# A change to a kernel

A Trainium2 kernel in raw Bass. Each change is traced through the code before it is run; then its result is given, and at the end why.

## The inputs

From the reference program:

~~~python
kernel_name = 'mk_decoder_preln_d1_seqx_r4_af5c03'
~~~

The reference program's inputs, by name, type and shape:

~~~text
x: float32 [8, 256, 512]
ctx_2048: float32 [8, 256, 512]
L0_attn_Wq: float32 [512, 512]
L0_attn_Wkv: float32 [512, 512]
L0_attn_Wo: float32 [512, 512]
L0_attn_bo: float32 [512]
L0_xattn_ssm_kernel: float32 [32, 512]
L0_xattn_D: float32 [32]
L0_ffn_gate_w: float32 [64, 512]
L0_ffn_e_bias: float32 [64]
L0_ffn_w1: float32 [64, 256, 512]
L0_ffn_w2: float32 [64, 512, 256]
L0_ffn_shared_up_w: float32 [1024, 512]
L0_ffn_shared_down_w: float32 [512, 1024]
~~~

## The kernel

This version passes the check below. Parts that the changes do not touch are left out, as marked.

~~~python
import numpy as np
from contextlib import ExitStack
import concourse.bass as bass
from concourse import mybir
P = 128
B, S, D = 8, 256, 512
T = B * S
NT = T // P
DC = D // P
H, KVH, HD = 16, 8, 32
NEG = -1e9
WIN, GLOB = 128, 64
# ... lines 13 to 15 left out
SH, SD = 32, 8
NPAIR = 36
E, K, NG, TKG, CAP, I = 64, 6, 8, 4, 128, 256
SHD = 1024
# ... lines 20 to 27 stand in the diff
        for name, bank in names:
            assert name not in self.at, name
# ... lines 30 to 32 left out
        self.after = [a + times * b for a, b in zip(before, per)]
    def bank(self, name):
        return self.at[name][0]
    def free(self, name, i=0):
        bank, n = self.at[name]
        return (self.before[bank] + n + 1) + i * self.per[bank]
    def drained(self, name, i=0):
        return self.free(name, i) + 1
    def all_drained(self, bank):
        return self.after[bank] + 1
    def filled(self, name, i=0):
        bank, n = self.at[name]
        return (self.before[bank] + n + 1) + i * self.per[bank]
def program(nc, a, out):
    f32, u32 = mybir.dt.float32, mybir.dt.uint32
    ALU, ACT, AX = mybir.AluOpType, mybir.ActivationFunctionType, mybir.AxisListType
    V, G, A, TE = nc.vector, nc.gpsimd, nc.scalar, nc.tensor
    ds = bass.ds
    toep = nc.dram_tensor("toeplitz_rows", (SH, P + D), f32, kind="Internal").ap()
    xrows = nc.dram_tensor("token_rows", (ROWS, XW), f32, kind="Internal").ap()
    ctx = ExitStack()
    with ctx:
        def sb(name, shape, dt=f32):
            return ctx.enter_context(nc.sbuf_tensor(name, shape, dt))
        def sem(name):
            return ctx.enter_context(nc.semaphore(name))
        X = sb("residual", [P, NT, D])
        QT2 = sb("features_T", [P, DC, T])
        x3T = QT2
        ident = sb("ident", [P, P])
        stats1 = sb("stats1", [P, 4, 6])
        meanvar1 = sb("meanvar1", [P, 4, 2])
        rstd1 = sb("rstd1", [P, 4])
        stats = sb("stats", [P, NT, 6])
        meanvar = sb("meanvar", [P, NT, 2])
        rstd = sb("rstd", [P, NT])
        minus_half = sb("minus_half", [P, NT])
# ... lines 70 to 77 left out
        tile_rows = sb("tile_rows", [P, 2])
        begun_mark = sb("begun_mark", [P, 1])
        AREA = 34400
        arena = sb("arena", [P, AREA])
        place = [0]
        def carve(shape, at=None, rows=P):
            n = int(np.prod(shape))
            if at is not None:
                place[0] = at
            v = arena[0:rows, place[0]:place[0] + n]
            place[0] += n
            assert place[0] <= AREA, place[0]
            if len(shape) > 1:
                names = "abcde"[:len(shape)]
                v = v.rearrange(f"p ({' '.join(names)}) -> p {' '.join(names)}",
                                **{c: s for c, s in zip(names, shape)})
            return v
# ... lines 95 to 97 left out
        bo = carve([D])
        rope = carve([2, 2, HD])
        bias = carve([KVH, QB, P])
        xln = carve([4, D])
        xl2 = xln
# ... lines 103 to 114 left out
        msum = carve([PAIRS, DC, 2])
        vmean = carve([2, 4, B])
# ... lines 117 to 122 stand in the diff
        oT = carve([4, 2 * QB * 64])
        mean_out = xln[:, 0, :]
        NTR = 4
        tring = carve([NTR, D], at=0)
        cring = carve([NTR, DC * B, 12])
        O2 = carve([DC, B, S])
        kvb = carve([NTR, DC * B, NPAIR], at=11904)
# ... lines 130 to 137 stand in the diff
        sdT = carve([SHD // P, D])
        gwT = carve([DC, E])
# ... lines 140 to 146 stand in the diff
        t3 = carve([NT, E])
        t4 = carve([NT, E])
# ... lines 149 to 156 left out
        key = carve([T // 2])
# ... lines 158 to 162 left out
        hid = carve([2, SHD // P, D], at=0)
        UE, NY = 8, 4
        GROUP = 2 * UE
# ... lines 166 to 177 left out
        ps = ctx.enter_context(nc.psum_tensor("ps", [P, NBANK, 512], f32))
        full = [sem(f"bank{k}_filled") for k in range(NBANK)]
        empt = [sem(f"bank{k}_drained") for k in range(NBANK)]
        w_loaded = sem("attention_weights_loaded")
        tables_loaded = sem("rope_bias_wo_loaded")
        tile_loaded = [sem(f"x_tile{u}_loaded") for u in range(4)]
        x_loaded = sem("x_loaded")
# ... lines 185 to 192 left out
        bo_added = sem("bo_added")
# ... lines 194 to 204 left out
        head_loaded = [sem(f"head_slot{k}_loaded") for k in range(NTR)]
        kv_ready = sem("kv_products_ready")
        qx_ready = sem("q_cyclic_ready")
        ffnw_loaded = sem("ffn_weights_loaded")
        conv_filled = [sem(f"head_slot{k}_multiplied") for k in range(NTR)]
# ... lines 210 to 216 stand in the diff
        x3_written = [sem(f"x3_slot{k}_written") for k in range(NX)]
        score_ready = sem("exp_logits_ready")
# ... lines 219 to 236 left out
        upper_written = sem("upper_result_rows_begun")
# ... lines 238 to 282 left out
        for part in ("xT", "qk", "kqT"):
# ... lines 284 to 286 left out
        for i in range(PAIRS):
            names = []
            pair_fills(i)
# ... lines 290 to 298 stand in the diff
        for c in range(2):
            names += [(("up", c, j), j % 4) for j in range(SHD // P)]
            names += [(("dn", c, j), 4 + j) for j in range(4)]
        names += [(("idxT",), 0)]
        FS = Fills(FC.after, names)
# ... lines 304 to 314 stand in the diff
            load(wq, "wq", w_loaded)
            load(wkv, "wkv", w_loaded)
# ... lines 317 to 322 left out
            for s in (*empt, *conv_used, *conv_filled, *y_filled, *y_ready, hsq_ready):
                sp.sem_inc(s, 1)
            sp.sem_inc(scatter_landed, 5)
            sp.sem_inc(conv_done, 2)
# ... lines 327 to 335 stand in the diff
            sp.dma_start(xrows[T:ROWS, D:XW], zeros[:, 0:E]).then_inc(zero_written, 16)
            sp.wait_ge(pad_ready, 1)
            sp.dma_start(toep[:], kpad[:]).then_inc(toep_written, 16)
            sp.wait_ge(full[FA1.bank(("vmid",))], FA1.filled(("vmid",)))
            sp.wait_ge(toep_written, 16)
            toep_v = bass.AP(toep.tensor, 1, [[P + D, SH], [1, P], [1, D]])
            with sp.Fori(0, SH // NTR) as i:
                for s in range(NTR):
                    sp.wait_ge(conv_filled[s], i + 1)
                    sp.wait_ge(toep_written, 16)
                    sp.dma_start(tring[:, s:s + 1, :], toep_v[ds(i * NTR + s, 1), :, :].rearrange("h p d -> p h d"))\
# ... lines 347 to 359 stand in the diff
                if s == 6:
# ... lines 361 to 367 stand in the diff
                load_expert(s, 0)
            with sp.Fori(1, E // UE) as i:
                for s in range(UE):
                    sp.wait_ge(scatter_begun, i * UE + (s - AHEAD + 1))
                    load_expert(s, i)
            sp.wait_ge(added, 16 * (E + len(TILE_LINKS)))
        @block.gpsimd
        def _(pool):
            G.memset(ident[:], 0.0)
            G.memset(minus_half[:], -0.5)
# ... lines 378 to 384 stand in the diff
            def ln1_rstd(i):
                for k, u in enumerate((slice(0, 2), slice(2, 4)) if i == 0 else (slice(0, 4),)):
                    pool.wait_ge(stats_ready, i + 1 + (k if i == 0 else 1))
# ... lines 388 to 395 stand in the diff
                        pool.wait_ge(empt[F.bank((f, m))], F.drained((f, m), n))
                    G.tensor_tensor(roped[:, m, :], by_cos[:, m, :], by_sin[:, m, :], ALU.add).then_inc(rope_ready, 1)
# ... lines 398 to 427 left out
            def pair_products(s, i):
# ... lines 429 to 432 left out
                rows = kvb[:, s, :, :].rearrange("p m (u n) -> p m u n", u=4)
# ... lines 434 to 444 left out
            def half_sums(s, i):
                pool.wait_ge(conv_used[s], i + 2)
                pv = prodb[:, s % 2, 2 * B:, :, :].rearrange("p m j k -> p (m j) k")
                G.tensor_tensor(halfsum[:, s % 2].rearrange("p m j k -> p (m j) k"), pv[:, :, 0:4], pv[:, :, 4:8],
                                ALU.add).then_inc(half_ready, 1)
            pair_products(0, 0)
            pair_products(1, 0)
# ... lines 452 to 476 stand in the diff
            for c in range(2):
                for j in range(SHD // P):
                    pool.wait_ge(empt[FS.bank(("up", c, j))], FS.drained(("up", c, j)))
# ... lines 480 to 494 left out
            G.tensor_tensor(W, W, cnt.unsqueeze(2).broadcast_to((P, NT, E)), ALU.mult)
# ... lines 496 to 502 stand in the diff
            def gather(s):
# ... lines 504 to 523 left out
            last = E // GROUP - 1
# ... lines 525 to 529 left out
            def group(j, more):
                tiles = 0
# ... lines 532 to 546 left out
        def _(act):
            def load(dst, name, s):
                act.dma_start(dst, a[name]).then_inc(s, 16)
            def evacuate(fills, name, i, dst, src, scale=None):
                bank = fills.bank(name)
                act.wait_ge(full[bank], fills.filled(name, i))
                kw = {} if scale is None else {"scale": scale}
                A.activation(dst, src, ACT.Copy, **kw).then_inc(empt[bank], 1)
            def quad(bank, rows=P):
                return ps[0:rows, bank, :].rearrange("p (c t) -> p c t", c=4)
# ... lines 557 to 578 left out
            def tokens_T(F, n):
                for u in range(4):
                    name = ("xT", u)
                    src = quad(F.bank(name))
                    if u == 2:
                        act.wait_ge(full[F.bank(name)], F.filled(name, n))
                        A.activation(xlnT[:, :, 1, 64:P], src[:, :, 0:64], ACT.Copy)
                        A.activation(xlnT[:, :, 1, 0:64], src[:, :, 64:P], ACT.Copy).then_inc(empt[F.bank(name)], 1)
                    else:
                        evacuate(F, name, n, xlnT[:, :, {0: 0, 1: 2, 3: 3}[u], :], src)
# ... lines 589 to 634 left out
            act.wait_ge(empt[FQ.bank(name)], FQ.drained(name))
# ... lines 636 to 638 left out
            load(ebias, "ebias", ffnw_loaded)
# ... lines 640 to 668 stand in the diff
                    evacuate(FE, ("xgT", s), i, xgT[:, s % 2, :, :], quad(FE.bank(("xgT", s))))
# ... lines 670 to 682 left out
        def _(dve):
# ... lines 684 to 723 left out
            def value_means(F, n):
                bank = F.bank(("vmean",))
                dve.wait_ge(full[bank], F.filled(("vmean",), n))
                V.tensor_scalar(vmean, ps[:, bank, 0:2 * B].rearrange("p (c b) -> p c b", c=2).unsqueeze(2)
                                .broadcast_to((P, 2, 4, B)), 1.0 / S, None, ALU.mult).then_inc(empt[bank], 1)
            def first_rows(F, n, j):
                bank = F.bank(("first", j))
# ... lines 731 to 737 stand in the diff
                bank = F.bank(("first", j))
                dve.wait_ge(empt[bank], F.drained(("first", j), n))
# ... lines 740 to 746 stand in the diff
                    dve.wait_ge(bo_added, i + 1)
# ... lines 748 to 772 stand in the diff
                    V.drain()
                    V.tensor_scalar(rstd1[:, first:end], meanvar1[:, first:end, 1], EPS, None, ALU.add)\
                     .then_inc(stats_ready, 1)
            def ln1(i):
# ... lines 777 to 783 stand in the diff
                V.drain()
                V.tensor_reduce(asum, xln, axis=AX.X, op=ALU.add, apply_absolute_value=True).then_inc(asum_ready, 1)
# ... lines 786 to 829 left out
            def attention(F, n, i, more):
# ... lines 831 to 867 left out
                else:
# ... lines 869 to 889 left out
                    project(F, "end", 1, i)
# ... lines 891 to 897 stand in the diff
                for t in range(first, end):
                    V.bn_aggr(meanvar[:, t, :], stats[:, t, :])
                V.drain()
                V.tensor_scalar(rstd[:, first:end], meanvar[:, first:end, 1], EPS, None, ALU.add).then_inc(stats2_ready, 1)
# ... lines 902 to 926 left out
            def head_products(s, i):
# ... lines 928 to 944 left out
                V.tensor_tensor(view(pr, 18, (32, 2 * M), (8, 2), (1, 2)), view(y, 3, (32, 2 * M), (1, 2), (16, 2)),
                                view(q, 0, (4, 2 * M), (0, 2), (1, 2)), ALU.mult).then_inc(conv_used[s], 1)
            def head_sums(s, i):
                dve.wait_ge(conv_used[s], i + 2)
                o = O2.rearrange("p l b s -> p (l b) s")[:, :, ds((i * NTR + s) * SD, SD)]
# ... lines 950 to 1013 stand in the diff
            V.drain()
# ... lines 1015 to 1175 left out
        def _(pe):
            def fill(fills, name, i=0):
                bank = fills.bank(name)
                pe.wait_ge(empt[bank], fills.free(name, i))
                return bank
# ... lines 1181 to 1189 left out
            def product(out_ap, pairs):
                for n, (lhsT, rhs) in enumerate(pairs):
                    ins = TE.matmul(out_ap, lhsT, rhs, start=(n == 0), stop=(n == len(pairs) - 1))
                return ins
            def keep_clock(bank, count):
                for k in range(count):
                    TE.matmul(ps[:, bank, :], ident[:], zeros[:], start=True, stop=True)
# ... lines 1197 to 1341 left out
            qk_T_out(FA0, 0)
# ... lines 1343 to 1358 stand in the diff
                        pe.wait_ge(empt[k], FQ.all_drained(k))
# ... lines 1360 to 1362 left out
                for c in range(DC):
                    ins = TE.transpose(ps[:, bank, c * P:(c + 1) * P], xl2[:, t % 4, c * P:(c + 1) * P], ident[:])
# ... lines 1365 to 1419 stand in the diff
                bank = fill(FC, ("selT", q))
                for k in range(4):
                    ins = TE.transpose(ps[:, bank, k * P:(k + 1) * P],
                                       sel[:, 4 * q + k, :, :].rearrange("p h e -> p (h e)"), ident[:])
# ... lines 1424 to 1434 stand in the diff
                for c in range(DC):
                    ins = TE.transpose(ps[:, bank, c * P:(c + 1) * P], xg[:, s, c * P:(c + 1) * P], ident[:])
                ins.then_inc(full[bank], 1)
            def hidden(s, i):
                pe.wait_ge(empt[FE.bank(("xgT", s))], FE.drained(("xgT", s), i))
                pe.wait_ge(wexp_loaded[s], i * 16 + 16)
                bank = fill(FE, ("h", s), i)
                for j in range(2):
                    ins = product(ps[:, bank, j * P:(j + 1) * P],
                                  [(wring[s][:, c * I + j * P:c * I + (j + 1) * P], xgT[:, s % 2, c, :])
                                   for c in range(DC)])
                ins.then_inc(full[bank], 1)
            def outputs(s, i):
                pe.wait_ge(hsq_ready, i * UE + (s + 2))
                pe.wait_ge(y_ready[(s - 2) % NY], i * (UE // NY) + ((s - 2) // NY + 2))
# ... lines 1450 to 1462 stand in the diff
                    b, half = (r - 9) // 3, (r - 9) % 3
# ... lines 1464 to 1466 left out
                    for k in range(4 * half, 4 * half + 4):
                        ins = TE.matmul(ps[:, 7, :], htile[:, k, :].rearrange("p (m b) -> p b m", b=2)[:, b, :], sdT[:, k, :],
# ... lines 1469 to 1480 stand in the diff
            for k in (4, 5):
                pe.wait_ge(empt[k], FS.all_drained(k))
            def experts(j, count, end=False):
                for r in range(1, count + 1):
                    if r < GROUP - 2 or not end:
                        tokens_T((r + 2) % UE, j * 2 + (r + 2) // UE)
                    if r < GROUP - 1 or not end:
# ... lines 1488 to 1495 stand in the diff
            experts(E // GROUP - 1, GROUP - 1, True)
def constants():
    f = np.float32
    half = HD // 2
# ... lines 1500 to 1549 left out
~~~

## The check

Each version is built for the chip and then run in the instruction-level simulator with its race detector on. The run must end, and the outputs must be finite and agree with the reference within bounds. A version can fail by a data race, a semaphore race, a deadlock, NaN or inf, wrong values, a read of memory that it has not written, or a refusal by the build. The simulator fills memory that was never written with NaN and refuses most reads of bytes that still belong to an earlier tile.

## Change 1, to the kernel above

~~~diff
--- before.py
+++ after.py
@@ -20,8 +20,10 @@
 ROWS = T + P
 XW = D + E
 EPS = 1e-5
-TILES3 = list(range(1, NT, 2)) + list(range(0, NT, 2))
+ODD, EVEN = list(range(1, NT, 2)), list(range(0, NT, 2))
 NBANK = 8
+def home(t):
+    return t % 2 * (NT // 2) + t // 2
 class Fills:
     def __init__(self, before, names, times=1):
         self.before, self.at, per = list(before), {}, [0] * NBANK
@@ -117,6 +119,8 @@
         asum = carve([4])
         edec = carve([4])
         cgate = carve([3])
+        by_parity = X[:].rearrange("p (g k) d -> p g k d", g=2)
+        rows_by_parity = lambda v: v.rearrange("(k g p) d -> p g k d", g=2, p=P)
         spare = QT2[:].rearrange("p c t -> p (c t)")
         kT = spare[:, 0:4 * 192].rearrange("p (b c t) -> p b c t", b=2, c=2)
         by_sin = spare[:, 3072:3072 + 3 * QK].rearrange("p (m d) -> p m d", m=3)
@@ -130,8 +134,9 @@
         qx = carve([NTR, DC * B, SD])
         prodb = carve([2, DC * B, 8, 8])
         halfsum = carve([2, 2 * B, 8, 4])
+        x3 = carve([4, D])
+        oeven, x3e = x3[:, 0:2, :], x3[:, 2:4, :]
         assert place[0] <= 25088
-        oeven = carve([NT // 2, D], at=11904)
         NW, AHEAD = 8, 6
         wfixed = carve([4, 2048], at=16896)
         suT = carve([DC, SHD])
@@ -140,7 +145,6 @@
         ebias = carve([E])
         tri = carve([64])
         NX = 4
-        x3 = carve([NX, D], at=0)
         W = carve([NT, E], at=9216)
         t1 = carve([NT, E])
         t2 = carve([NT, E])
@@ -210,7 +214,11 @@
         conv_used = [sem(f"head_slot{k}_products_taken") for k in range(NTR)]
         half_ready = sem("head_half_sums_ready")
         conv_done = sem("heads_convolved")
+        aside_filled = sem("even_tiles_transposed")
+        aside_drained = sem("even_tiles_evacuated")
         even_added = sem("even_tiles_added")
+        x3e_ready = sem("even_x3_ready")
+        x3e_written = sem("even_x3_written")
         stats3_ready = sem("ln3_stats_ready")
         rstd3_ready = sem("ln3_rstd_ready")
         x3_ready = [sem(f"x3_slot{k}_ready") for k in range(NX)]
@@ -290,9 +298,9 @@
             FA.append(Fills(FA[-1].after if FA else FA0.after, names))
         FA1 = FA[-1]
         FQ = Fills(FA1.after, [(("x2T", t), 4 + t % 4) for t in range(NT)])
-        names = [(("o", t), 4 * (t % 2) + t // 2 % 4) for t in sorted(range(NT), key=lambda t: t % 2)]
-        names += [(("x3T", t), 4 + k % 4) for k, t in enumerate(TILES3)]
-        names += [(("logit", 0), 2), (("logit", 1), 3)]
+        names = [(("o", t), 4 + k % 4) for k, t in enumerate(ODD)]
+        names += [(("x3T", t), 4 + k % 4) for k, t in enumerate(ODD)]
+        names += [(("logit", 0), 3), (("logit", 1), 3)]
         names += [(("selT", q), 4 + q) for q in range(2)]
         FC = Fills(FQ.after, names)
         names = []
@@ -304,11 +312,17 @@
         FE = Fills(FS.after, [(("xgT", s), s % 2) for s in range(UE)] + [(("h", s), 2 + s % 2) for s in range(UE)]
                    + [(("tile_up", k), 6) for k in range(2)] + [(("tile_dn",), 7)],
                    E // UE)
+        HEAD_LOOPS = SH // NTR - 4
+        ASIDE = {19: ("o", 0), 20: ("o", 1), 21: ("o", 2), 22: ("o", 3),
+                 28: ("x", 0), 29: ("x", 1), 30: ("x", 2), 31: ("x", 3)}
+        aside_turn = {h: k for k, h in enumerate(sorted(ASIDE))}
+        def aside_banks(h):
+            return 4 * (h % 2) + 2, 4 * (h % 2) + 3
         block = ctx.enter_context(nc.Block())
         @block.sync
         def _(sp):
             for u in range(4):
-                sp.dma_start(X[:, u, :], a["x"][u * P:(u + 1) * P, :]).then_inc(tile_loaded[u], 16)
+                sp.dma_start(X[:, home(u), :], a["x"][u * P:(u + 1) * P, :]).then_inc(tile_loaded[u], 16)
             def load(dst, name, s):
                 sp.dma_start(dst, a[name]).then_inc(s, 16)
             sp.wait_ge(tile_loaded[1], 16)
@@ -327,9 +341,10 @@
             sp.wait_ge(tables_loaded, 16 * 4)
             for i in range(1, PAIRS):
                 if i > 1:
-                    sp.wait_ge(x_loaded, i * 16 - 16)
-                sp.dma_start(X[:, i * 4:i * 4 + 4, :],
-                             a["x"][i * (4 * P):(i + 1) * (4 * P), :].rearrange("(t p) d -> p t d", p=P)).then_inc(x_loaded, 16)
+                    sp.wait_ge(x_loaded, i * 32 - 32)
+                for g in range(2):
+                    sp.dma_start(by_parity[:, g, 2 * i:2 * i + 2, :],
+                                 rows_by_parity(a["x"])[:, g, 2 * i:2 * i + 2, :]).then_inc(x_loaded, 16)
             sp.wait_ge(consts_ready, 1)
             sp.dma_start(out[T:ROWS, :], zeros[:]).then_inc(zero_written, 16)
             sp.dma_start(xrows[T:ROWS, 0:D], zeros[:]).then_inc(zero_written, 16)
@@ -347,13 +362,15 @@
                       .then_inc(head_loaded[s], 16)
                     sp.dma_start(cring[:, s, :, :].rearrange("p m i -> p (m i)"),
                                  a["ctxE"][ds((i * NTR + s) * P, P), :]).then_inc(head_loaded[s], 16)
-            for k, t in enumerate(TILES3):
+            for k, t in enumerate(ODD):
                 sp.wait_ge(x3_ready[k % NX], k // NX + 1)
                 sp.dma_start(xrows[t * P:(t + 1) * P, 0:D], x3[:, k % NX, :]).then_inc(x3_written[k % NX], 16)
             sp.wait_ge(gates_ready, 1)
             sp.dma_start(xrows[0:T, D:XW].rearrange("(t p) c -> p t c", p=P), W).then_inc(gates_written, 16)
             def load_expert(s, i):
                 sp.dma_start(wring[s], a["wexp"][ds((i * UE + s) * P, P), :]).then_inc(wexp_loaded[s], 16)
+            for k in range(NX):
+                sp.wait_ge(x3_written[k], 16 * (NT // 2 // NX))
             for s in range(UE):
                 if s == 4:
                     sp.wait_ge(upper_written, 16)
@@ -361,7 +378,7 @@
                     for first, last in ((0, 3), (4, 6), (7, 7)):
                         name = ("dn", last // 4, last % 4)
                         sp.wait_ge(empt[FS.bank(name)], FS.drained(name))
-                        sp.dma_start(out[0:T, :].rearrange("(t p) d -> p t d", p=P)[:, first:last + 1, :],
+                        sp.dma_start(rows_by_parity(out[0:T, :])[:, 0, first:last + 1, :],
                                      X[:, first:last + 1, :]).then_inc(out_written, 16)
                 if s >= AHEAD:
                     sp.wait_ge(scatter_begun, s - AHEAD + 1)
@@ -378,7 +395,6 @@
             G.memset(minus_one[:], -1.0)
             G.memset(zeros[:], 0.0)
             G.memset(kpad[:, 0:P], 0.0)
-            G.iota(tile_rows[:], [[P, 2]], base=T // 8, channel_multiplier=1, allow_small_or_imprecise_dtypes=True)
             G.drain()
             G.affine_select(out=ident[:], in_=ident[:], compare_op=ALU.not_equal, fill=1.0, base=0,
                             pattern=[[-1, P]], channel_multiplier=1).then_inc(consts_ready, 1)
@@ -388,8 +404,9 @@
                     G.tensor_tensor(rstd1[:, u], rstd1[:, u], minus_half[:, u], ALU.pow).then_inc(rstd_ready, 1)
             def add_bias(i):
                 pool.wait_ge(xln_ready, i * 4 + 4)
-                G.tensor_tensor(X[:, ds(i * 4, 4), :], X[:, ds(i * 4, 4), :],
-                                bo.unsqueeze(1).broadcast_to((P, 4, D)), ALU.add).then_inc(bo_added, 1)
+                xt = by_parity[:, :, 2 * i:2 * i + 2, :]
+                G.tensor_tensor(xt, xt, bo.unsqueeze(1).unsqueeze(1).broadcast_to((P, 2, 2, D)), ALU.add)\
+                 .then_inc(bo_added, 1)
             def rotate(F, n):
                 for m in range(3):
                     for f in "kq":
@@ -452,25 +469,36 @@
             for k, tiles in enumerate((slice(0, NT - 4), slice(NT - 4, NT))):
                 pool.wait_ge(stats2_ready, k + 1)
                 G.tensor_tensor(rstd[:, tiles], rstd[:, tiles], minus_half[:, tiles], ALU.pow).then_inc(rstd2_ready, 1)
-            last = SH // NTR - 1
-            with pool.Fori(0, last) as i:
+            def add_even(h):
+                pool.wait_ge(aside_drained, aside_turn[h] + 1)
+                for k in range(2):
+                    at = home(2 * (2 * ASIDE[h][1] + k))
+                    ins = G.tensor_tensor(X[:, at, :], X[:, at, :], oeven[:, k, :], ALU.add)
+                ins.then_inc(even_added, 1)
+            def rstd3(parity, n, first=0, end=NT // 2):
+                pool.wait_ge(stats3_ready, n)
+                r = rstd[:].rearrange("p (k g) -> p g k", g=2)[:, parity, first:end]
+                G.tensor_tensor(r, r, minus_half[:, first:end], ALU.pow).then_inc(rstd3_ready, 1)
+            with pool.Fori(0, HEAD_LOOPS) as i:
                 for s in range(NTR):
                     pair_products((s + 2) % NTR, i + (s + 2) // NTR)
                     half_sums(s, i)
-            for s in range(NTR):
-                if s < NTR - 2:
-                    pair_products(s + 2, last)
-                half_sums(s, last)
-            for t in range(0, NT, 2):
-                pool.wait_ge(empt[FC.bank(("o", t))], FC.drained(("o", t)))
-                G.tensor_tensor(X[:, t, :], X[:, t, :], oeven[:, t // 2, :], ALU.add).then_inc(even_added, 1)
-            for half in range(2):
-                pool.wait_ge(stats3_ready, half + 1)
-                r = rstd[:].rearrange("p (k g) -> p g k", g=2)[:, 1 - half, :]
-                G.tensor_tensor(r, r, minus_half[:, 0:NT // 2], ALU.pow).then_inc(rstd3_ready, 1)
+            for h in range(HEAD_LOOPS * NTR, SH):
+                if h + 2 < SH:
+                    pair_products((h + 2) % NTR, (h + 2) // NTR)
+                half_sums(h % NTR, h // NTR)
+                if ASIDE.get(h + 1, " ")[0] == "o":
+                    add_even(h + 1)
+                if h == 24:
+                    rstd3(0, 1)
+            rstd3(1, 2, 0, NX)
+            rstd3(1, 3, NX, NT // 2)
             pool.wait_ge(sel_ready, 1)
             for h in range(2):
                 G.iota(rev[h * E:(h + 1) * E, :], [[-1, T // 2]], base=T - h * (T // 2), channel_multiplier=0,
+                       allow_small_or_imprecise_dtypes=True)
+            for k in range(4):
+                G.iota(tile_rows[32 * k:32 * k + 32, :], [[T // 8, 2]], base=32 + 64 * k, channel_multiplier=1,
                        allow_small_or_imprecise_dtypes=True)
             G.iota(slotno, [[1, P]], base=0, channel_multiplier=0, allow_small_or_imprecise_dtypes=True)
             G.drain().then_inc(rev_ready, 1)
@@ -496,7 +524,8 @@
             G.drain()
             G.tensor_scalar(W, W, 2.5, None, ALU.mult).then_inc(gates_ready, 1)
             for k in range(NX):
-                pool.wait_ge(x3_written[k], 16 * (NT // NX))
+                pool.wait_ge(x3_written[k], 16 * (NT // 2 // NX))
+            pool.wait_ge(x3e_written, 16 * (NT // 2))
             pool.wait_ge(gates_written, 16)
             pool.wait_ge(zero_written, 16 * 3)
             pool.wait_ge(idx_ready, 1)
@@ -640,29 +669,59 @@
             load(tri, "tri", ffnw_loaded)
             A.drain()
             qv = QT2[:].rearrange("p l (b s) -> p (l b) s", b=B)
-            with act.Fori(0, SH // NTR) as i:
+            def queries(s, i):
+                h = i * NTR + s
+                act.wait_ge(conv_used[s], i + 1)
+                A.activation(qx[:, s, :, :], qv[:, :, ds(h * SD, SD)], ACT.Copy).then_inc(qx_ready, 1)
+            def evacuate_even(h):
+                what, n = ASIDE[h]
+                act.wait_ge(aside_filled, aside_turn[h] + 1)
+                if what == "o" and n:
+                    act.wait_ge(even_added, n)
+                for k, bank in enumerate(aside_banks(h)):
+                    t = 2 * (2 * n + k)
+                    if what == "o":
+                        ins = A.activation(oeven[:, k, :], ps[:, bank, :], ACT.Copy)
+                    else:
+                        ins = A.activation(x3T[:, :, t * P:(t + 1) * P], quad(bank), ACT.Copy)
+                ins.then_inc(aside_drained, 1)
+            def store_even(n):
+                act.wait_ge(x3e_ready, n + 1)
+                for k in range(2):
+                    t = 2 * (2 * n + k)
+                    act.dma_start(xrows[t * P:(t + 1) * P, 0:D], x3e[:, k, :]).then_inc(x3e_written, 16)
+            with act.Fori(0, HEAD_LOOPS) as i:
                 for s in range(NTR):
-                    h = i * NTR + s
-                    act.wait_ge(conv_used[s], i + 1)
-                    A.activation(qx[:, s, :, :], qv[:, :, ds(h * SD, SD)], ACT.Copy).then_inc(qx_ready, 1)
-            for t in range(0, NT, 2):
-                evacuate(FC, ("o", t), 0, oeven[:, t // 2, :], ps[:, FC.bank(("o", t)), :])
-            for t in TILES3:
+                    queries(s, i)
+            for h in range(HEAD_LOOPS * NTR, SH + 1):
+                if h < SH:
+                    queries(h % NTR, h // NTR)
+                if h - 1 in ASIDE:
+                    if ASIDE[h - 1][0] == "x":
+                        store_even(ASIDE[h - 1][1])
+                    evacuate_even(h - 1)
+            up_v = lambda c, j: hid[:, c, j, :]
+            def hidden_out(c, j):
+                bank = FS.bank(("up", c, j))
+                act.wait_ge(full[bank], FS.filled(("up", c, j)))
+                A.activation(up_v(c, j), ps[:, bank, :], ACT.Relu).then_inc(empt[bank], 1)
+            def logits_out(parity):
+                bank = FC.bank(("logit", parity))
+                act.wait_ge(full[bank], FC.filled(("logit", parity)))
+                A.activation(t1.rearrange("p (k g) e -> p g k e", g=2)[:, parity], ps[:, bank, :].rearrange("p (t e) -> p t e", e=E),
+                             ACT.Exp, scale=-1.0).then_inc(empt[bank], 1)
+            logits_out(0)
+            hidden_out(0, 0)
+            for k, t in enumerate(ODD):
                 name = ("x3T", t)
                 evacuate(FC, name, 0, x3T[:, :, t * P:(t + 1) * P], quad(FC.bank(name)))
-            for k in range(2):
-                act.wait_ge(full[2 + k], FC.filled(("logit", k)))
-                A.activation(t1[:, 8 * k:8 * k + 8, :], ps[:, 2 + k, :].rearrange("p (t e) -> p t e", e=E),
-                             ACT.Exp, scale=-1.0).then_inc(empt[2 + k], 1)
-            out_v = out[0:T, :].rearrange("(t p) d -> p t d", p=P)
-            act.dma_start(out_v[:, NT // 2:, :], X[:, NT // 2:, :]).then_inc(upper_written, 16)
-            for k in range(NX):
-                act.wait_ge(x3_written[k], 16 * (NT // NX))
+                if k == NX - 1:
+                    hidden_out(0, 1)
+            logits_out(1)
+            act.dma_start(rows_by_parity(out[0:T, :])[:, 1, :, :], by_parity[:, 1, :, :]).then_inc(upper_written, 16)
             for c in range(2):
-                for j in range(SHD // P):
-                    bank = FS.bank(("up", c, j))
-                    act.wait_ge(full[bank], FS.filled(("up", c, j)))
-                    A.activation(hid[:, c % 2, j, :], ps[:, bank, :], ACT.Relu).then_inc(empt[bank], 1)
+                for j in range(2 if c == 0 else 0, SHD // P):
+                    hidden_out(c, j)
             with act.Fori(0, E // GROUP) as j:
                 for r in range(GROUP):
                     s, i = r % UE, j * 2 + r // UE
@@ -731,7 +790,7 @@
                 dve.wait_ge(bo_added, j + 1)
                 dve.wait_ge(full[bank], F.filled(("first", j), n))
                 for b in range(2):
-                    xt = X[0:64, 4 * j + 2 * b, :]
+                    xt = X[0:64, home(4 * j + 2 * b), :]
                     ins = V.tensor_tensor(xt, xt, ps[64 * b:64 * b + 64, bank, :], ALU.add)
                 ins.then_inc(empt[bank], 1)
             def first_stats(F, n, j):
@@ -740,7 +799,7 @@
                 G, middle = (FA[j + 1], ("wo", "mid")) if j < PAIRS - 1 else (F, ("end", "mid"))
                 dve.wait_ge(empt[G.bank(middle)], G.drained(middle))
                 for b in range(2):
-                    V.bn_stats(stats[:, 4 * j + 2 * b, :], X[:, 4 * j + 2 * b, :])
+                    V.bn_stats(stats[:, 4 * j + 2 * b, :], X[:, home(4 * j + 2 * b), :])
             def project(F, key, part, i):
                 bank = F.bank((key, part))
                 if part == 0:
@@ -748,25 +807,25 @@
                 dve.wait_ge(full[bank], F.filled((key, part)))
                 if part == "mid":
                     for b in range(2):
-                        xt = X[64:P, ds(i * 4 + 2 * b, 1), :].rearrange("p t d -> p (t d)")
+                        xt = X[64:P, home(i * 4 + 2 * b), :]
                         ins = V.tensor_tensor(xt, xt, ps[64 * b:64 * b + 64, bank, :], ALU.add)
                     ins.then_inc(empt[bank], 1)
                 else:
-                    xt = X[:, ds(i * 4 + (2 * part + 1), 1), :].rearrange("p t d -> p (t d)")
+                    xt = X[:, home(i * 4 + (2 * part + 1)), :]
                     V.tensor_tensor(xt, xt, ps[:, bank, :], ALU.add).then_inc(empt[bank], 1)
             def ln2_stats(F, key, part, i):
                 bank = F.bank((key, part))
                 dve.wait_ge(empt[bank], F.drained((key, part)))
                 V.bn_stats(stats[:, ds(i * 4 + (2 * part + 1), 1), :].rearrange("p t d -> p (t d)"),
-                           X[:, ds(i * 4 + (2 * part + 1), 1), :].rearrange("p t d -> p (t d)"))
+                           X[:, home(i * 4 + (2 * part + 1)), :])
             def ln1_stats(i):
                 if i:
-                    dve.wait_ge(x_loaded, i * 16)
+                    dve.wait_ge(x_loaded, i * 32)
                 for first, end in ((0, 2), (2, 4)) if i == 0 else ((0, 4),):
                     for u in range(first, end):
                         if i == 0:
                             dve.wait_ge(tile_loaded[u], 16)
-                        V.bn_stats(stats1[:, u, :], X[:, ds(i * 4 + u, 1), :].rearrange("p t d -> p (t d)"))
+                        V.bn_stats(stats1[:, u, :], X[:, home(i * 4 + u), :])
                     V.drain()
                     for u in range(first, end):
                         V.bn_aggr(meanvar1[:, u, :], stats1[:, u, :])
@@ -777,7 +836,7 @@
                 for u in range(4):
                     if u % 2 == 0:
                         dve.wait_ge(rstd_ready, i + 2 if i else 1 + u // 2)
-                    V.tensor_scalar(xln[:, u, :], X[:, ds(i * 4 + u, 1), :].rearrange("p t d -> p (t d)"),
+                    V.tensor_scalar(xln[:, u, :], X[:, home(i * 4 + u), :],
                                     meanvar1[:, u, 0:1], rstd1[:, u:u + 1], ALU.subtract, ALU.mult)\
                      .then_inc(xln_ready, 1)
             def gate_sums():
@@ -891,7 +950,7 @@
                     ln2_stats(F, "end", 1, i)
                     ln2_variances(NT - 4, NT)
             def ln2(t):
-                V.tensor_scalar(xl2[:, t % 4, :], X[:, t, :], meanvar[:, t, 0:1], rstd[:, t:t + 1],
+                V.tensor_scalar(xl2[:, t % 4, :], X[:, home(t), :], meanvar[:, t, 0:1], rstd[:, t:t + 1],
                                 ALU.subtract, ALU.mult).then_inc(xl2_ready, 1)
             def ln2_variances(first, end):
                 V.drain()
@@ -950,64 +1009,82 @@
                 V.tensor_reduce(o[:, 0:2 * B, :], prodb[:, s % 2, 0:2 * B], axis=AX.X, op=ALU.add)
                 dve.wait_ge(half_ready, i * NTR + s + 1)
                 V.tensor_reduce(o[:, 2 * B:, :], halfsum[:, s % 2], axis=AX.X, op=ALU.add).then_inc(conv_done, 1)
+            def ln3_stats(t):
+                V.bn_stats(stats[:, t, :], X[:, home(t), :])
+            def ln3_variances(parity, first=0, end=NT // 2):
+                V.drain()
+                for t in (EVEN, ODD)[parity][first:end]:
+                    V.bn_aggr(meanvar[:, t, :], stats[:, t, :])
+                V.drain()
+                V.tensor_scalar(rstd[:].rearrange("p (k g) -> p g k", g=2)[:, parity, first:end],
+                                meanvar[:].rearrange("p (k g) s -> p g k s", g=2)[:, parity, first:end, 1], EPS, None,
+                                ALU.add).then_inc(stats3_ready, 1)
+            def ln3(dst, t):
+                return V.tensor_scalar(dst, X[:, home(t), :], meanvar[:, t, 0:1], rstd[:, t:t + 1],
+                                       ALU.subtract, ALU.mult)
+            def even_stats(n):
+                dve.wait_ge(even_added, n + 1)
+                for k in range(2):
+                    ln3_stats(2 * (2 * n + k))
+            def even_ln3(n):
+                if n == 0:
+                    dve.wait_ge(rstd3_ready, 1)
+                else:
+                    dve.wait_ge(aside_filled, 4 + n)
+                    dve.wait_ge(x3e_written, 32 * n)
+                for k in range(2):
+                    ins = ln3(x3e[:, k, :], 2 * (2 * n + k))
+                ins.then_inc(x3e_ready, 1)
             head_products(0, 0)
-            last = SH // NTR - 1
-            with dve.Fori(0, last) as i:
+            with dve.Fori(0, HEAD_LOOPS) as i:
                 for s in range(NTR):
                     head_products((s + 1) % NTR, i + (s + 1) // NTR)
                     head_sums(s, i)
-            for s in range(NTR):
-                if s < NTR - 1:
-                    head_products(s + 1, last)
-                head_sums(s, last)
-            V.drain()
-            def ln3_stats(t):
-                if t % 2:
-                    dve.wait_ge(empt[FC.bank(("o", t))], FC.drained(("o", t)))
-                else:
-                    dve.wait_ge(even_added, t // 2 + 1)
-                V.bn_stats(stats[:, t, :], X[:, t, :])
-            def ln3_variances(tiles):
-                V.drain()
-                for t in tiles:
-                    V.bn_aggr(meanvar[:, t, :], stats[:, t, :])
-                V.drain()
-                g = tiles[0]
-                V.tensor_scalar(rstd[:].rearrange("p (k g) -> p g k", g=2)[:, g, :],
-                                meanvar[:].rearrange("p (k g) s -> p g k s", g=2)[:, g, :, 1], EPS, None,
-                                ALU.add).then_inc(stats3_ready, 1)
-            odd, even = TILES3[:NT // 2], TILES3[NT // 2:]
-            for t in odd:
-                bank = FC.bank(("o", t))
-                dve.wait_ge(full[bank], FC.filled(("o", t)))
-                V.tensor_tensor(X[:, t, :], X[:, t, :], ps[:, bank, :], ALU.add).then_inc(empt[bank], 1)
-                if t > 1:
-                    ln3_stats(t - 2)
-            ln3_stats(odd[-1])
-            ln3_variances(odd)
-            for t in even[:3]:
-                ln3_stats(t)
-            for k, t in enumerate(TILES3):
-                if k == NX:
-                    for u in even[3:]:
-                        ln3_stats(u)
-                    ln3_variances(even)
-                if k % (NT // 2) == 0:
-                    dve.wait_ge(rstd3_ready, k // (NT // 2) + 1)
-                if k >= NX:
-                    before = ("x3T", TILES3[k - NX])
-                    dve.wait_ge(full[FC.bank(before)], FC.filled(before))
-                    dve.wait_ge(x3_written[k % NX], 16 * (k // NX))
-                V.tensor_scalar(x3[:, k % NX, :], X[:, t, :], meanvar[:, t, 0:1], rstd[:, t:t + 1],
-                                ALU.subtract, ALU.mult).then_inc(x3_ready[k % NX], 1)
+            for h in range(HEAD_LOOPS * NTR, SH):
+                if h + 1 < SH:
+                    head_products((h + 1) % NTR, (h + 1) // NTR)
+                head_sums(h % NTR, h // NTR)
+                if 19 <= h < 23:
+                    even_stats(h - 19)
+                if h == 23:
+                    ln3_variances(0)
+                if 24 <= h < 28:
+                    even_ln3(h - 24)
+            V.drain()
+            def odd_sums(first, end):
+                for k in range(first, end + 1):
+                    if k < end:
+                        t = ODD[k]
+                        bank = FC.bank(("o", t))
+                        dve.wait_ge(full[bank], FC.filled(("o", t)))
+                        V.tensor_tensor(X[:, home(t), :], X[:, home(t), :], ps[:, bank, :], ALU.add).then_inc(empt[bank], 1)
+                    if k > first:
+                        before = ODD[k - 1]
+                        dve.wait_ge(empt[FC.bank(("o", before))], FC.drained(("o", before)))
+                        ln3_stats(before)
+                ln3_variances(1, first, end)
+            def odd_ln3(first, end):
+                dve.wait_ge(rstd3_ready, 2 if first == 0 else 3)
+                for k in range(first, end):
+                    if k >= NX:
+                        before = ("x3T", ODD[k - NX])
+                        dve.wait_ge(full[FC.bank(before)], FC.filled(before))
+                        dve.wait_ge(x3_written[k % NX], 16 * (k // NX))
+                    ln3(x3[:, k % NX, :], ODD[k]).then_inc(x3_ready[k % NX], 1)
+            odd_sums(0, NX)
+            dve.wait_ge(aside_filled, 8)
+            dve.wait_ge(x3e_written, 16 * (NT // 2))
+            odd_ln3(0, NX)
+            odd_sums(NX, NT // 2)
+            odd_ln3(NX, NT // 2)
             dve.wait_ge(ffnw_loaded, 16 * 5)
             tile64 = (P, NT, E)
             V.memset(W, 1.0)
             V.drain()
             V.memset(W[:, :, 0:1], 0.0)
             for k in range(2):
-                half = t1[:, 8 * k:8 * k + 8, :]
-                dve.wait_ge(empt[2 + k], FC.drained(("logit", k)))
+                half = t1.rearrange("p (k g) e -> p g k e", g=2)[:, k]
+                dve.wait_ge(empt[FC.bank(("logit", k))], FC.drained(("logit", k)))
                 V.tensor_scalar(half, half, 1.0, None, ALU.add)
                 V.drain()
                 V.reciprocal(half, half)
@@ -1343,16 +1420,32 @@
             pe.wait_ge(tables_loaded, 16 * 4)
             for i in range(PAIRS):
                 attention(FA[i], 0, i, i < PAIRS - 1)
-            def convolve(s, i):
+            def bank_group_free(s, i):
+                pe.wait_ge(conv_used[(s + 2) % NTR], i + (s // 2 + 1))
+            def convolve(s, i, asides=0):
                 pe.wait_ge(head_loaded[s], i * 32 + 32)
                 pe.wait_ge(kv_ready, i * NTR + s + 1)
-                pe.wait_ge(conv_used[(s + 2) % NTR], i + (s // 2 + 1))
+                bank_group_free(s, i)
                 for lt in range(DC):
+                    if asides and lt == 2:
+                        pe.wait_ge(aside_drained, asides)
                     ins = product(ps[:, 4 * (s % 2) + lt, :].rearrange("p (u n) -> p u n", n=16)[:, :, 0:9],
                                   [(tring[:, s, (lt - mt) * P:(lt - mt + 1) * P],
                                     kvb[:, s, mt * B:(mt + 1) * B, :].rearrange("p b n -> p (b n)"))
                                    for mt in range(lt + 1)])
                 ins.then_inc(conv_filled[s], 1)
+            def transpose_even(h):
+                what, n = ASIDE[h]
+                bank_group_free(h % NTR, h // NTR)
+                if what == "o":
+                    pe.wait_ge(conv_done, SH // 2 + 2)
+                else:
+                    pe.wait_ge(x3e_ready, n + 1)
+                for k, bank in enumerate(aside_banks(h)):
+                    for c in range(DC):
+                        src = O2[:, c, 2 * n + k, 0:P] if what == "o" else x3e[:, k, c * P:(c + 1) * P]
+                        ins = TE.transpose(ps[:, bank, c * P:(c + 1) * P], src, ident[:])
+                ins.then_inc(aside_filled, 1)
             for t in range(NT):
                 if t == 2:
                     for k in range(4):
@@ -1365,55 +1458,62 @@
                 ins.then_inc(full[bank], 1)
             for k in range(4, NBANK):
                 pe.wait_ge(empt[k], FQ.all_drained(k))
-            with pe.Fori(0, SH // NTR - 1) as i:
+            with pe.Fori(0, HEAD_LOOPS) as i:
                 for s in range(NTR):
                     convolve((s + 1) % NTR, i + (s + 1) // NTR)
-            for s in range(1, NTR):
-                convolve(s, SH // NTR - 1)
-            pe.wait_ge(conv_done, SH // 2 + 2)
-            pe.wait_ge(conv_used[NTR - 2], SH // NTR + 1)
-            for k, t in enumerate(sorted(range(NT), key=lambda t: t % 2)):
-                bank = fill(FC, ("o", t))
-                if k == NT // 2:
-                    pe.wait_ge(conv_used[NTR - 1], SH // NTR + 1)
-                    keep_clock(bank, 2)
-                    pe.wait_ge(conv_done, SH + 2)
-                at = (t % 2) * P
-                for c in range(DC):
-                    ins = TE.transpose(ps[:, bank, c * P:(c + 1) * P], O2[:, c, t // 2, at:at + P], ident[:])
-                ins.then_inc(full[bank], 1)
+            for h in range(HEAD_LOOPS * NTR + 1, SH):
+                if h in ASIDE:
+                    transpose_even(h)
+                convolve(h % NTR, h // NTR, aside_turn[h] + 1 if h in ASIDE else 0)
             def logits(t):
-                name = ("x3T", t)
-                pe.wait_ge(empt[FC.bank(name)], FC.drained(name))
-                bank = fill(FC, ("logit", t // 8))
-                ins = product(ps[:, bank, (t % 8) * E:(t % 8 + 1) * E],
+                if t in ODD:
+                    name = ("x3T", t)
+                    pe.wait_ge(empt[FC.bank(name)], FC.drained(name))
+                bank = fill(FC, ("logit", t % 2))
+                ins = product(ps[:, bank, (t // 2) * E:(t // 2 + 1) * E],
                               [(x3T[:, c, t * P:(t + 1) * P], gwT[:, c, :]) for c in range(DC)])
-                if t in (NT // 2 - 2, NT - 2):
+                if t >= NT - 2:
                     ins.then_inc(full[bank], 1)
-            pe.wait_ge(ffnw_loaded, 16 * 5)
-            for k, t in enumerate(TILES3):
-                bank = fill(FC, ("x3T", t))
-                if k == 0:
-                    keep_clock(bank, 8)
-                pe.wait_ge(x3_ready[k % NX], k // NX + 1)
-                for c in range(DC):
-                    ins = TE.transpose(ps[:, bank, c * P:(c + 1) * P], x3[:, k % NX, c * P:(c + 1) * P], ident[:])
-                ins.then_inc(full[bank], 1)
-                if k:
-                    logits(TILES3[k - 1])
-            logits(TILES3[-1])
             def shared_up(c, js):
+                tiles = [x3T[:, k, :].rearrange("p (a h t) -> p a h t", h=2, t=P)[:, 4 * c:4 * c + 4, 0, :] for k in range(DC)]
                 for j in js:
                     bank = fill(FS, ("up", c, j))
-                    product(ps[:, bank, :], [(suT[:, k, j * P:(j + 1) * P], x3T[:, k, c * 512:(c + 1) * 512])
-                                             for k in range(DC)]).then_inc(full[bank], 1)
+                    product(ps[:, bank, :].rearrange("p (a t) -> p a t", t=P),
+                            [(suT[:, k, j * P:(j + 1) * P], tiles[k]) for k in range(DC)]).then_inc(full[bank], 1)
             def shared_down(c, js):
                 pe.wait_ge(hid_ready, (c + 1) * (SHD // P))
                 for j in js:
                     bank = fill(FS, ("dn", c, j))
                     product(ps[:, bank, :], [(hid[:, c % 2, k, j * P:(j + 1) * P], sdT[:, k, :])
                                              for k in range(SHD // P)]).then_inc(full[bank], 1)
-            shared_up(0, range(SHD // P))
+            def transpose_odd(first, end):
+                for k in range(first, end):
+                    t = ODD[k]
+                    bank = fill(FC, ("x3T", t))
+                    pe.wait_ge(x3_ready[k % NX], k // NX + 1)
+                    for c in range(DC):
+                        ins = TE.transpose(ps[:, bank, c * P:(c + 1) * P], x3[:, k % NX, c * P:(c + 1) * P], ident[:])
+                    ins.then_inc(full[bank], 1)
+                    if k > first:
+                        logits(ODD[k - 1])
+                logits(ODD[end - 1])
+            pe.wait_ge(ffnw_loaded, 16 * 5)
+            pe.wait_ge(conv_used[NTR - 2], SH // NTR + 1)
+            for k, t in enumerate(EVEN):
+                if k % 2 == 0:
+                    pe.wait_ge(aside_drained, 5 + k // 2)
+                logits(t)
+            pe.wait_ge(conv_done, SH + 2)
+            for t in ODD:
+                bank = fill(FC, ("o", t))
+                for c in range(DC):
+                    ins = TE.transpose(ps[:, bank, c * P:(c + 1) * P], O2[:, c, t // 2, P:2 * P], ident[:])
+                ins.then_inc(full[bank], 1)
+            shared_up(0, range(1))
+            transpose_odd(0, NX)
+            shared_up(0, range(1, 2))
+            transpose_odd(NX, NT // 2)
+            shared_up(0, range(2, SHD // P))
             shared_up(1, range(3))
             pe.wait_ge(sel_ready, 1)
             for q in range(2):
@@ -1424,11 +1524,10 @@
                 ins.then_inc(full[bank], 1)
             shared_up(1, range(3, SHD // P))
             shared_down(0, range(4))
-            shared_down(1, range(2))
+            shared_down(1, range(3))
             pe.wait_ge(idxf_ready, 1)
             bank = fill(FS, ("idxT",))
             TE.transpose(ps[:, bank, 0:E], idxf, ident[0:E, 0:E]).then_inc(full[bank], 1)
-            shared_down(1, range(2, 3))
             def tokens_T(s, i):
                 pe.wait_ge(xg_loaded[s], i * 16 + 16)
                 bank = fill(FE, ("xgT", s), i)
@@ -1450,13 +1549,13 @@
                 product(ps[:, 4 + s % 2, :], [(hsq[:, s % 2, j, :], wring[s][:, DC * I + j * D:DC * I + (j + 1) * D])
                                               for j in range(2)]).then_inc(y_filled[s], 1)
             def tile_part(r, j):
-                rows = [x3T[:, c, T // 2:T].rearrange("p (g m a) -> p g a m", m=2 * P, a=2)[:, ds(j >> 1, 1), ds(j & 1, 1), :]
-                        .rearrange("p g a m -> p (g a m)") for c in range(DC)]
+                rows = [x3T[:, c, :].rearrange("p (g k h m a) -> p g h a k m", g=2, k=4, h=2, a=2)
+                        [:, ds(j >> 1, 1), 1, ds(j & 1, 1), :, :].rearrange("p g a k m -> p (g a k) m") for c in range(DC)]
                 if r in (1, 3, 5, 7):
                     q = r // 2
                     bank = fill(FE, ("tile_up", q % 2), j * 2 + q // 2)
                     for u in range(2):
-                        ins = product(ps[:, bank, u * 2 * P:(u + 1) * 2 * P],
+                        ins = product(ps[:, bank, u * 2 * P:(u + 1) * 2 * P].rearrange("p (k m) -> p k m", k=4),
                                       [(suT[:, c, (2 * q + u) * P:(2 * q + u + 1) * P], rows[c]) for c in range(DC)])
                     ins.then_inc(full[bank], 1)
                 if r in (9, 10, 12, 13):
@@ -1469,12 +1568,11 @@
                                         start=(k == 0), stop=(k == 7))
                     if half:
                         ins.then_inc(full[7], 1)
-            tokens_T(0, 0)
-            tokens_T(1, 0)
             bank = fill(FS, ("dn", 1, 3))
             for k in range(SHD // P):
-                if k == SHD // P // 2:
-                    hidden(0, 0)
+                if k == SHD // P - 3:
+                    tokens_T(0, 0)
+                    tokens_T(1, 0)
                 ins = TE.matmul(ps[:, bank, :], hid[:, 1, k, 3 * P:4 * P], sdT[:, k, :], start=(k == 0),
                                 stop=(k == SHD // P - 1))
             ins.then_inc(full[bank], 1)
@@ -1488,8 +1586,9 @@
                         hidden((r + 1) % UE, j * 2 + (r + 1) // UE)
                     outputs(r % UE, j * 2 + r // UE)
                     tile_part(r, j)
+            hidden(0, 0)
+            tokens_T(2, 0)
             outputs(0, 0)
-            tokens_T(2, 0)
             hidden(1, 0)
             with pe.Fori(0, E // GROUP - 1) as j:
                 experts(j, GROUP)
~~~

### Trace

1. The diff in order.
 - `home(t)` and ODD/EVEN replace TILES3, and X is stored by parity.
 - `oeven` and `x3` move behind `halfsum`. New semaphores are added for the asides and for even x3.
 - FC puts odd "o" and odd "x3T" on banks 4 to 7, and both "logit" fills on bank 3.
 - ASIDE places even-tile work at heads 19-22 and 28-31, on banks 2,3 or 6,7.
 - SP loads x by parity (32 per pair), stores odd x3, and waits on x3_written before expert loads.
 - Pool gets a new `add_bias` view, `add_even`, `rstd3` and a moved `tile_rows`.
 - ACT gets `queries`, `evacuate_even`, `store_even`, `logits_out` and `hidden_out`.
 - DVE gets even_stats, even_ln3, odd_sums, odd_ln3 and a parity `half`.
 - PE gets `transpose_even`, even logits before the odd "o" transposes, and new shared_up and tile_part views.

2. X indexing. Tile t=2k+g lives at 8g+k. For i=1, g=1 the load fills `by_parity[:,1,2:4]` from tiles 5 and 7, and home(5)=10, home(7)=11. The pair count is 2 DMAs × 16 = 32, and DVE waits `i * 32`. SP's wait for i=3 is 64, which pairs 1 and 2 supply. The indices agree, and only full totals are waited for.

3. Arena addresses in elements: tring 0-2048, cring (4·32·12=1536) to 3584, O2 (4·8·256=8192) to 11776. kvb starts at 11904 and takes 4608, to 16512. qx ends at 17536, prodb at 21632, halfsum at 22656, x3 at 24704. That is below the asserted 25088. wfixed spans 16896-25088 and so covers x3. Could an expert load overwrite x3 while PE still reads it? SP first waits `gates_ready`, which depends on the last logits, and those come after all x3T transposes. x3_written covers the DMA reads. This closes.

4. Do the asides deadlock at heads 19-22? PE before convolve(19) needs conv_done 18, the sums through head 15. ACT evacuates 19 after queries(20), which wait conv_used[0]>=6, products(16). Pool adds after half_sums(18). For head 22, evacuation waits even_added 3, which Pool posts after half_sums(20), needing products(20). All of these precede convolve(22), so there is no cycle.

5. Heads 28-31. DVE's even_ln3(1) at h=25 waits aside_filled 5, which is transpose_even(28). That needs convolve(27), products(26) (issued just before at h=25) and Pool's pair 27, issued at Pool's h=25. x3e_written 32 needs ACT at h=29 after queries(29), conv_used[1]>=8, products(25). The last, even_ln3(3) at h=27, needs transpose(30), hence products(28), done first at h=27; it also needs 96 written, from store_even(2) after queries(31). This closes as well.

6. Could ACT's even x3T evacuation destroy queries in QT2? Even tiles occupy columns s 0-127 of each batch. Queries of head h read s from 8h, so from h=16 on they read s>=128, and the two are disjoint.

7. Banks. convolve waits `aside_drained` before lt==2, so banks 2,3 or 6,7 are drained before reuse. Even logits on bank 3 follow `conv_used[NTR - 2]`>=9, that is 1+8, products(30). The odd "o" fills on banks 4-7 follow conv_done 34 = 2+32, so product reads of head 31 are over. The removed conv_used[3] wait is covered by that.

8. Tile rows. The new tile_part columns give token 1024g+256k+128+4m+2b+a, and in units of four tokens 256g+64k+32+m. The iota writes base 32+64k with step 256 over g, which matches if its channel count starts at the slice; the reader of tile_rows is left out. The matmul output split k=4, m=64 is 256 columns. Nothing is found on the printed lines.

9. The logits move earlier. Where does `logits_out(0)` write, and is that memory dead? `W = carve([NT, E], at=9216)` takes 1024, so t1 is 10240-11264. O2 is 3584-11776, so t1 lies inside O2. O2 plane c=3 starts at 3584+3·2048=9728, and element (b, s) is at 9728+256b+s.

10. By hand: `t1.rearrange("p (k g) e -> p g k e", g=2)[:, parity]` with parity 0 writes 10240+128k+e, e 0-63. k=0: 10240 is b=2, s=0-63, an even tile already transposed. k=1: 10368-9728=640, which is b=2, s=128-191. k=7: 11136-9728=1408, b=5, s=128-191. So k=1,3,5,7 land on O2[:, 3, 2..5, 128:192], the odd half.

11. Who still reads it? PE runs `for k, t in enumerate(EVEN): ... logits(t)`, and t=14 increments full[3]. Only after that come `pe.wait_ge(conv_done, SH + 2)` and the transposes of `O2[:, c, t // 2, P:2 * P]` for odd t. Tiles 5, 7, 9 and 11 (b=2..5) read exactly those columns at c=3.

12. Does anything order the ACT write with these PE reads? ACT waits only for full[3] at logit 0. PE waits conv_done (DVE) and empt of banks 4-7: the first four are already satisfied from FQ, the later four come from DVE's odd sums. odd_sums waits full and empt of the "o" banks only. Before odd_ln3 DVE waits aside_filled 8 and x3e_written 128, neither a signal after logits_out(0) nor a hold on ACT. PE first waits for logit 0 drained in the odd logits, after every "o" transpose. The pair is unordered in both directions. The Trainium skill's overview calls engines independent processors and unsynced access to the same memory a hazard.

13. The other early ACT write, hidden_out(0,0), goes to hid 0-512, over tring slot 0. PE finished that slot in convolve(28) before filling bank 0. hid reaches O2 only at up (0,7), 3584-4096, after the odd transposes. That one is safe.

14. Forecast: t1 overlaps O2's odd columns while the transposes are pending, on every schedule without an ordering edge. The race detector should report ACT's Exp write against PE's reads. Wrong values for four odd tiles would follow where the write lands first, but the race is met first.

Verdict before the run: it fails with a data race (chance of passing: 5 in 100).

### Result

The version failed with a data race.

~~~text
RaceCondition: Single-core race (core 0)
WRITE(arena) without proper synchronization with prior op READ(arena) which is PE instruction #1416, but this WRITE is only synchronized with PE instructions through #1404.
Prior Instruction I-6046 :  PE Matmult out=[dt.float32@ps_set+3456:[[4096, 128], [1, 128]]] in=[dt.float32@ident_set:[[128, 128], [1, 128]], dt.float32@arena_set+10368:[[34400, 128], [1, 128]]] start_tensor_calc=True stop_tensor_calc=True is_transpose=True tile_size=(128, 128) tile_position=(0, 0)  update:S[bank6_filled]++1
Current Instruction I-1806 : ACT Activation wait:S[bank3_filled]>=28 out=[dt.float32@arena_set+10240:[[34400, 128], [128, 8], [1, 64]]] in=[dt.float32@ps_set+1536:[[4096, 128], [1, 512]], 0, -1, 0] func=ActivationFunctionType.Exp  update:S[bank3_drained]++1
~~~

## Trying a fix

Steps 10 to 12 found it: the Exp write at 10240 (stride 128, runs of 64) is `logits_out(0)`, held only by bank3_filled; PE #1416, reading 10368, is an odd "o" transpose after #1404. ACT must wait for the last one, ("o", 15); the other early write, `hidden_out(0, 0)`, is safe.

~~~diff
--- before.py
+++ after.py
@@ -711,4 +711,5 @@
                 A.activation(t1.rearrange("p (k g) e -> p g k e", g=2)[:, parity], ps[:, bank, :].rearrange("p (t e) -> p t e", e=E),
                              ACT.Exp, scale=-1.0).then_inc(empt[bank], 1)
+            act.wait_ge(full[FC.bank(("o", ODD[-1]))], FC.filled(("o", ODD[-1])))
             logits_out(0)
             hidden_out(0, 0)
~~~

PE finishes ("o", 15) after every other "o" transpose, so its count on bank 7 frees all of O2 under t1. No cycle arises: those transposes wait for DVE's odd sums, and of ACT these sums need only earlier work. The next increment on that bank is a later PE fill, ordered after the counted one. The risk is a later fault in left-out lines, such as the order of bank drains around idxT or the reader of `tile_rows`. Chance of passing: 77 in 100.

The patched version failed with a data race.

~~~text
RaceCondition: Serialization hazard (Pool instruction with Q7 core 2 writing SBUF partitions 32-47 then Pool instruction with Q7 core 0 writing SBUF partitions 32-47): the earlier instruction is Pool instruction #290 and engine Pool is only synchronized with Pool instructions through #289 when the current instruction issues; two Q7 cores both reading, or both writing, the same 16 SBUF partitions at the same time can corrupt data and hang the Pool engine (seen on trn2 hardware). Make the Pool engine wait for the earlier instruction's completion before it issues the current one.
Earlier instruction:
I-691 :  PL Iota wait:S[selection_ready]>=1 out=[dt.float32@arena_set+12288:[[34400, 64], [1, 1024]]] pattern=[[-1, 1024]] base=2048 channel_multiplier=0 
Current instruction:
I-694 :  PL Iota out=[dt.float32@tile_rows_set+64:[[2, 32], [1, 2]]] pattern=[[256, 2]] base=96 channel_multiplier=1 
~~~

### A second try, on top of the first

The first fault is gone; another that it hid now shows. The earlier iota fills `rev[0:64]`, so its core 2 serves partitions 32-47; the current one, `tile_rows` with k=1 (base 96), starts at partition 32, so its core 0 serves them, and Pool knows completion only through #289. Change 1 turned one 128-row iota, drained before `affine_select`, into four 32-row ones beside undrained iotas. k=3 repeats it at 96-111 against the `rev` iota that starts at 64. The `slotno` iota, whose row count is in a left-out line, likely meets k=1 too. Pool must finish other iotas first. Put the four after `slotno` with a drain between; the existing drain then closes them. Among themselves they touch separate partitions.

~~~diff
--- before.py
+++ after.py
@@ -498,8 +498,9 @@
                 G.iota(rev[h * E:(h + 1) * E, :], [[-1, T // 2]], base=T - h * (T // 2), channel_multiplier=0,
                        allow_small_or_imprecise_dtypes=True)
+            G.iota(slotno, [[1, P]], base=0, channel_multiplier=0, allow_small_or_imprecise_dtypes=True)
+            G.drain()
             for k in range(4):
                 G.iota(tile_rows[32 * k:32 * k + 32, :], [[T // 8, 2]], base=32 + 64 * k, channel_multiplier=1,
                        allow_small_or_imprecise_dtypes=True)
-            G.iota(slotno, [[1, P]], base=0, channel_multiplier=0, allow_small_or_imprecise_dtypes=True)
             G.drain().then_inc(rev_ready, 1)
             for c in range(2):
~~~

The drain makes every earlier Pool write complete before the four slices, and the drain that posts `rev_ready` completes them before any later Pool work. Order `rev`, then `slotno` is what the passing kernel had, so no new pair of cores meets. No count or address changes. What remains is a fault further on, hidden until now: the sort, the idxT bank order or the expert loop, partly in left-out lines. Chance of passing: 80 in 100.

The patched version passed the check.

The run confirms both hunks together; the first alone had removed the arena race, and moving `slotno` was not tested apart from the drain. Simulator only; the patched version was not run on a chip. The patch cures both faults. It gives up overlap of the even Exp with the odd "o" transposes. The first try said that ACT must wait for ("o", 15); that is later than the overlap needs, since by step 11 the last transpose that reads under t1 is that of ("o", 11). Another place, not tried: calling `hidden_out(0, 0)` first, since PE fills that bank after them. The `slotno` conflict guessed at a left-out line.

## Why change 1 failed

A wait covers only the PE work ahead of the increment it counts. Before the change every "o" transpose preceded the logits, so the logit semaphore also protected O2. The patched wait counts tile 15's last transpose; the Trainium skill's TensorE page says that matmuls complete in program order.

The second rule concerns Pool. Its cores are counted from an operand's start partition, so writes with different starts can put two cores on the same 16 partitions. Program order does not separate them: the skill's GPSIMD page says that consecutive Pool instructions are no barrier between cores. The early 128-row iota started at partition 0, with a drain behind it.

A chip is exposed to both (not run): an early Exp write could corrupt up to four odd tiles, and the hazard of two cores is real on trn2.

The trace in hindsight. Steps 9 to 12 decided the first failure and hold: t1 inside O2, `k=1: 10368-9728=640`, and the logit signal ahead of the odd transposes. Step 8 fell short: it checked the values of `tile_rows` and found nothing on the printed lines, but the four start partitions and the undrained `rev` iotas stood there, enough to show the second fault. Its doubt about the channel count was beside that point. The patched version passes with those iota values unchanged, which agrees with step 8's arithmetic.

To carry over. When a consumer stage is issued ahead of the last reads of a buffer whose space it reuses, compute the overlap through the strided view and check that its semaphore comes after those reads, not merely after the stage's own inputs. When a Pool instruction is moved, split or given another start partition, check which core serves each of its groups of 16 partitions against every Pool instruction not yet waited for.
